# A change to a kernel

A Trainium2 kernel in Tile for eight cores. Each change is traced through the code before it is run; then its result is given, and at the end why.

## The inputs

From the reference program:

~~~python
kernel_name = 'mk_flamingo_gated_d2_seqx_r4_0f6c3f'
~~~

The reference program's inputs, by name, type and shape, before any split over the cores:

~~~text
x: bfloat16 [4, 1024, 256]
ctx_1024: bfloat16 [4, 77, 256]
g_xattn: bfloat16 [2]
g_ffn: bfloat16 [2]
L0_xattn_wq: bfloat16 [256, 256]
L0_xattn_bq: bfloat16 [256]
L0_xattn_wk: bfloat16 [256, 256]
L0_xattn_bk: bfloat16 [256]
L0_xattn_wv: bfloat16 [256, 256]
L0_xattn_bv: bfloat16 [256]
L0_xattn_wo: bfloat16 [256, 256]
L0_xattn_bo: bfloat16 [256]
L0_ffn_w1_w: bfloat16 [1024, 256]
L0_ffn_w1_s: bfloat16 [1024]
L0_ffn_w2_w: bfloat16 [1024, 256]
L0_ffn_w2_s: bfloat16 [1024]
L0_ffn_h1_w: bfloat16 [1024, 1024]
L0_ffn_h1_s: bfloat16 [1024]
L0_ffn_h2_w: bfloat16 [1024, 1024]
L0_ffn_h2_s: bfloat16 [1024]
L0_ffn_w3_w: bfloat16 [256, 1024]
L0_ffn_w3_s: bfloat16 [256]
L1_xattn_ln_scale: bfloat16 [256]
L1_xattn_ln_bias: bfloat16 [256]
L1_xattn_Wq: bfloat16 [256, 512]
L1_xattn_Wkv: bfloat16 [256, 1024]
L1_xattn_Wo: bfloat16 [512, 256]
L1_ffn_Wq: bfloat16 [256, 512]
L1_ffn_Wkv: bfloat16 [256, 1024]
L1_ffn_Ws: bfloat16 [256, 8]
L1_ffn_Wo: bfloat16 [8, 64, 256]
L1_ffn_bo: bfloat16 [8, 256]
~~~

## The kernel

This version passes the check below. Parts that the changes do not touch are left out, as marked.

~~~python
import numpy as np
import ml_dtypes
from concourse import bass, mybir
from concourse.libnrt import (
    PhysicalAddress,
    get_dma_mask_from_physical,
    logical_to_physical_core_id,
)
ACT = mybir.ActivationFunctionType
OP = mybir.AluOpType
BF = mybir.dt.bfloat16
F32 = mybir.dt.float32
EPS = 1e-5
NK = 77
# ... lines 15 to 21 left out
def pair_transfers(arm, sem, pieces):
# ... lines 23 to 30 left out
    for i, (dst, src) in enumerate(pieces):
        sel = sum(1 << e for e in engines[i * per : (i + 1) * per])
        out.append(
# ... lines 34 to 40 left out
    return out, per * len(pieces)
class Tile:
    def __init__(self, k, pool, shape, dt, name, tag=None, bufs=None):
        self.k, self.pool, self.shape, self.dt, self.name, self.tag, self.bufs = k, pool, shape, dt, name, tag, bufs
        self.real = None
    def alloc(self):
        if self.real is None:
            kw = {} if self.tag is None else dict(tag=self.tag, bufs=self.bufs)
# ... lines 49 to 54 stand in the diff
class Schedule:
    HOP = 0.2
    TABLE = 1.3
    PENALTY = 0.5
    WINDOW, PHASE, DUTY, SLOW = 3.4133, 1.69, 3200, 1.625
    FILL = 256
    def __init__(self):
        self.ops, self.last, self.readers, self.rank = [], {}, {}, 0
        self.filler, self.fill_end = None, 0.0
        self.immediate = False
    def op(self, ways, fn=None, reads=(), writes=(), table=None, lat=0.0, after=(), name="", soft=False):
        if not isinstance(ways, dict):
            ways = {ways[0]: (ways[1], fn)}
        tiles = []
        for key in list(reads) + list(writes):
            t = key[0] if isinstance(key, tuple) else key
            if isinstance(t, Tile) and t not in tiles:
                tiles.append(t)
        if self.immediate:
            for t in tiles:
                t.alloc()
            next(iter(ways.values()))[1]()
            return None
        o = Op()
        o.ways, o.prio, o.table, o.lat, o.name, o.soft = ways, self.rank, table, lat, name, soft
        o.deps, o.succ, o.end = set(after), [], None
        for key in reads:
            if key in self.last:
                o.deps.add(self.last[key])
            self.readers.setdefault(key, []).append(o)
        for key in writes:
            if key in self.last:
                o.deps.add(self.last[key])
            o.deps.update(r for r in self.readers.get(key, ()) if r is not o)
            self.readers[key] = []
            self.last[key] = o
        o.uses = [t for t in tiles if t.tag is not None]
        self.ops.append(o)
        return o
    def plan(self, slots):
        free = dict(slots)
        for i, o in enumerate(self.ops):
            o.n, o.ready, o.succ = len(o.deps), 0.0, []
            for d in o.deps:
                d.succ.append(o)
        avail = {"PE": 0.0, "ACT": 0.0, "DVE": 0.0, "POOL": 0.0, "SP": 0.0, "TIME": 0.0}
# ... lines 101 to 103 left out
        table = "exp"
        gelus = sum(o.table == "gelu" for o in self.ops)
        ready = [o for o in self.ops if o.n == 0]
        left = {}
        for o in self.ops:
            for t in o.uses:
                left[t] = left.get(t, 0) + 1
        releases, held = [], set()
        time, done, order = 0.0, 0, []
        index = {o: i for i, o in enumerate(self.ops)}
        while done < len(self.ops):
# ... lines 115 to 119 left out
            for o in ready:
                if o.ready > time + 1e-9 or (o.soft and table != "exp" and gelus):
                    continue
                need = {}
                for t in o.uses:
# ... lines 125 to 128 left out
                for e, (cost, _) in o.ways.items():
                    if avail[e] > time + 1e-9:
                        continue
                    key = (o.prio, index[o])
                    if e == "ACT" and o.table and o.table != table:
                        key = (o.prio + self.PENALTY, index[o])
                        cost += self.TABLE
                    if len(o.ways) > 1:
                        key = key + (0 if e in PREFER else 1,)
                    if best is None or key < best[0]:
                        best = (key, o, e, cost)
            if best is None:
# ... lines 141 to 144 left out
                ):
# ... lines 146 to 148 left out
                    order.append((time, "PE", self.filler))
# ... lines 150 to 153 left out
                if not nxt:
                    stuck = [(o.name, [t.tag for t in o.uses]) for o in ready][:20]
                    raise RuntimeError(f"no order found: {free} {stuck}")
                time = min(nxt)
                continue
            _, o, e, cost = best
            ready.remove(o)
            if e == "ACT" and o.table:
                table = o.table
                gelus -= o.table == "gelu"
            for t in o.uses:
                if t not in held:
                    held.add(t)
# ... lines 167 to 173 left out
            order.append((time, e, o))
            for t in o.uses:
                left[t] -= 1
                if left[t] == 0:
                    releases.append((end + self.HOP, t.tag))
            for s in o.succ:
                s.n -= 1
                same = len(s.ways) == 1 and e in s.ways and o.lat == 0.0
                s.ready = max(s.ready, end + (0.06 if same else self.HOP))
                if s.n == 0:
                    ready.append(s)
            done += 1
# ... lines 186 to 205 stand in the diff
    return (n + 62) / 1200.0 + (0.09 if scaled else 0.0)
def dve(n, mode=1):
    return 0.065 + n / (960.0 * mode)
class Kernel:
    BANK = 512
    GROUPS = [[0],[1],[2],[3]]
    ORDER = [
        "A2", "A3", "C0", "E0", "last old", "A1", "L", "A0", "C3", "B1", "B0", "own old", "W1", "C2", "C1",
        "B2", "E1", "Q2", "B3", "E2", "Q3", "W2", "own new", "last new", "Q0", "part", "Q1", "W3",
    ]
    def __init__(self, tc, ins, outs):
        self.tc, self.nc = tc, tc.nc
        self.ins = {k: v[:] for k, v in ins.items()}
        self.outs = [o[:] for o in outs]
        self.NG = len(self.GROUPS)
        self.GS = [128 * len(g) for g in self.GROUPS]
        self.group = {b: (g, i) for g, bs in enumerate(self.GROUPS) for i, b in enumerate(bs)}
        self.safe = False
        self.serial = 0
    def run(self):
        tc = self.tc
        with (
            tc.sbuf_pool(name="w", bufs=1) as wp,
            tc.sbuf_pool(name="act", bufs=1) as ap,
            tc.sbuf_pool(name="rot", bufs=2) as rp,
            tc.psum_pool(name="ps2", bufs=2) as p2,
            tc.psum_pool(name="ps1", bufs=4) as p1,
# ... lines 233 to 239 stand in the diff
            with tc.If(flag > 0):
                self.safe = self.S.immediate = True
                self.network()
    def rot(self, shape, dt, tag, bufs):
        self.serial += 1
        if tag.endswith("_256"):
            bufs = min(bufs, self.GS.count(256))
        if tag.startswith("h_"):
            tag, bufs = "h" + tag[2:], 3 if tag == "h_256" else 4
        self.slots[tag] = bufs
        pool = "fp" if tag[0] == "h" else "rp"
        return Tile(self, lambda: getattr(self, pool), shape, dt, f"{tag}_{self.serial}", tag, bufs)
    def ps(self, shape, dt):
        self.serial += 1
        self.slots["mm"] = 4
        return Tile(self, lambda: self.p1, shape, dt, f"mm_{self.serial}", "mm", 4)
    def ps2(self, shape, dt):
        self.serial += 1
        self.slots["s2"] = 2
        return Tile(self, lambda: self.p2, shape, dt, f"s2_{self.serial}", "s2", 2)
    def keep(self, pool, shape, dt, name):
        t = Tile(self, lambda: pool, shape, dt, name)
        t.alloc()
        return t
    def rank(self, stage):
        self.S.rank = self.ORDER.index(stage)
    def network(self):
        tc, S = self.tc, self.S
        self.slots = {}
# ... lines 269 to 275 stand in the diff
            self.persistent()
        S.rank = 0
        for g in range(self.NG):
            self.rank(f"A{g}")
            self.xattn0(g)
        if not self.safe:
            self.rank("L")
            self.prep_late()
        self.scale_ffn()
        for g in range(self.NG):
            self.rank(f"B{g}")
            self.ffn0(g)
            if g == 0:
                S.op(("POOL", 1.0), self.enter, reads=[self.xr[1][0]], writes=["coll"], name="coll")
        S.op(("TIME", 0.0), self.swap, reads=["ffn"], writes=["pd"], after=self.ffn_last, name="swap")
        for g in range(self.NG):
# ... lines 292 to 295 left out
            S.op(
                ("POOL", 1.0), lambda g=g: self.exchange(g),
# ... lines 298 to 300 left out
        if self.safe:
            S.rank = 0
        self.attn()
        if not self.safe:
# ... lines 305 to 309 left out
    def fill(self):
        t = self.ps([128, 256], F32)
        t.alloc()
        self.nc.tensor.matmul(t[:], lhsT=self.idle[:, 0:128], rhs=self.idle[:], start=True, stop=True)
    def enter(self):
        nc, t = self.nc, self.kT[1][0]
        nc.gpsimd.tensor_copy(t[:, 0, 0:1], self.xr[1][0][:, 0:1])
        shared = [t[:] for t in self.kT[1] + self.v[1] + self.every]
        self.coll = self.tc.collective(replica_groups=GROUP, shared_outs=shared, sems=self.NG + 4)
        self.cc = self.coll.__enter__()
    def swap(self):
        self.ffn_cm.__exit__(None, None, None)
        self.pd_cm = self.tc.sbuf_pool(name="pd_safe" if self.safe else "pd", bufs=1)
# ... lines 323 to 330 stand in the diff
        t = self.keep(self.wp, [128, k, n], BF, name.replace("L1_", "n_"))
        src = self.ins[name]
        if len(src.shape) == 3:
# ... lines 334 to 341 stand in the diff
        xv = ins["x"][0].rearrange("(b p) d -> p b d", p=128)
        nc.sync.dma_start(out=self.x[:, 0:2, :], in_=xv[:, 0:2, :])
        self.ident = keep(wp, [128, 128], BF, "ident")
        ident = nc.inline_tensor(np.eye(128).astype(ml_dtypes.bfloat16), name="ident_c")
        nc.sync.dma_start(out=self.ident[:], in_=ident[:])
        self.ctx = keep(wp, [NK, 256], BF, "ctx")
        nc.scalar.dma_start(out=self.ctx[:], in_=ins["ctx_1024"][0])
        self.ones = keep(wp, [1, 256], BF, "ones")
# ... lines 350 to 357 stand in the diff
        self.mask = keep(wp, [128, 2], F32, "mask")
        mask = nc.inline_tensor(np.stack([1 - m, m], 1).astype(np.float32), name="mask_c")
        for i, name in ((1, "bq"), (0, "bk"), (2, "bv")):
# ... lines 361 to 368 stand in the diff
            self.S.op(("POOL", 0.55), lambda: nc.gpsimd.dma_start(out=out, in_=src), writes=[key], lat=3.0, name="load")
        late(self.gb[:, 0:2], ins["g_xattn"].partition_broadcast(128), self.gb)
        late(self.gb[:, 2:4], ins["g_ffn"].partition_broadcast(128), (self.gb, 1))
        self.vec = keep(wp, [4, 128], BF, "vec")
        r = 0
        for name in ("L1_xattn_ln_scale", "L1_xattn_ln_bias"):
            n = ins[name].shape[0] // 128
            nc.sync.dma_start(out=self.vec[r : r + n, :], in_=ins[name].rearrange("(m p) -> m p", p=128))
            r += n
        self.loaded(2.5, (self.x, 0), (self.x, 1))
        self.loaded(3.0, self.ident, self.ctx)
        self.loaded(4.2, self.wqT, self.rowb)
        self.loaded(4.7, self.wkT, self.mask)
        self.loaded(5.2, (self.x, 2), (self.x, 3))
        self.loaded(6.0, self.wvT)
        self.loaded(7.0, self.woT)
        self.loaded(9.0, self.vec)
    def load_ffn(self):
# ... lines 387 to 406 stand in the diff
            self.Wq1 = self.rows("L1_xattn_Wq", 2, 512)
            self.Wo1 = self.rows("L1_xattn_Wo", 4, 256)
            self.Wkv2 = self.rows("L1_ffn_Wkv", 2, 1024)
            self.Wq2 = self.rows("L1_ffn_Wq", 2, 512)
            self.Ws = self.rows("L1_ffn_Ws", 2, 8)
            self.Wo2 = self.rows("L1_ffn_Wo", 4, 256)
            self.bo2 = self.keep(self.wp, [8, 256], BF, "bo2")
            self.nc.sync.dma_start(out=self.bo2[:], in_=self.ins["L1_ffn_bo"][:, :])
            self.loaded(11.5, *[(self.w1T, k) for k in range(2)], s1)
            self.loaded(13.5, *[(self.w2T, k) for k in range(2)], s2)
            self.loaded(21.5, *[(self.h1T, k) for k in range(8)], s3)
            self.loaded(29.5, *[(self.h2T, k) for k in range(8)], s4)
            self.loaded(31.5, *[(self.w3T, k) for k in range(8)], s5)
# ... lines 420 to 422 left out
    def scale_ffn(self):
        nc, S = self.nc, self.S
        for stage, name, w in (
            ("W1", "w1", self.w1T), ("W1", "w2", self.w2T), ("W2", "h1", self.h1T), ("W3", "h2", self.h2T), ("W3", "w3", self.w3T),
        ):
            self.rank(stage)
            s = self.ws[f"L0_ffn_{name}_s"]
            n = 256 if name == "w3" else 1024
            for k in range(2 if name in ("w1", "w2") else 8):
                def mul(eng, k=k, w=w, s=s):
                    eng.tensor_tensor(w[:, k, :], w[:, k, :], s[:], op=OP.mult)
                ways = {"DVE": (dve(n, 2), lambda mul=mul: mul(nc.vector))}
                if name[0] != "w" or name == "w3":
                    ways["POOL"] = (0.05 + n / 500.0, lambda mul=mul: mul(nc.gpsimd))
                S.op(ways, reads=[(w, k), s], writes=[(w, k)])
# ... lines 438 to 445 stand in the diff
        nc.gpsimd.memset(self.v1[:, :, 64:65], 1.0)
        self.tg = keep(wp, [128, 4], F32, "tg")
        self.ctxT = keep(wp, [128, 2, 80], BF, "ctxT")
        self.k0 = [keep(wp, [128, 2, 80], BF, f"k0_{e}") for e in range(2)]
        self.k1 = keep(wp, [128, 4, 80], BF, "k1")
        self.vf = keep(wp, [128, 4], F32, "vf")
        self.xr = [[keep(ap, [128, 256], F32, f"x{s}_{b}") for b in range(4)] for s in range(2)]
        self.xr.append(self.xr[0])
        self.kT = [[keep(ap, [128, 4, GS[g]], BF, f"kT{s}_{g}") for g in range(NG)] for s in range(2)]
        self.v = [[keep(ap, [128, GS[g] // 128, 8, 65], BF, f"v{s}_{g}") for g in range(NG)] for s in range(2)]
        for g in range(NG):
            nc.gpsimd.memset(self.v[0][g][:, :, :, 64:65], 1.0)
        self.qT = [keep(ap, [128, 4, GS[g]], BF, f"qT2_{g}") for g in range(NG)]
        self.sc = [keep(ap, [128, 8], F32, f"sc{b}") for b in range(4)]
        self.scT = [keep(ap, [8, 128], BF, f"scT{b}") for b in range(4)]
        self.ob = [keep(ap, [128, 8, 64], BF, f"ob2_{b}") for b in range(4)]
        self.oT = [keep(ap, [128, 4, 128], BF, f"oT2_{b}") for b in range(4)]
        self.y = [keep(ap, [128, 258], BF, f"y{b}") for b in range(4)]
        self.every = [keep(ap, [128, 8, 258 if b == 3 else 256], BF, f"every{b}") for b in range(4)]
        self.rz = keep(ap, [128, 128], F32, "rz")
# ... lines 466 to 468 left out
    def copy(self, out, inp, n, reads, writes, speed=1, scale=None):
        nc = self.nc
        def a():
            if scale is None:
                nc.scalar.activation(out(), inp(), ACT.Copy)
            else:
                nc.scalar.activation(out(), inp(), ACT.Copy, scale=scale)
        def v():
            if scale is None:
                nc.vector.tensor_copy(out(), inp())
            else:
                nc.vector.tensor_scalar(out(), inp(), scale, None, OP.mult)
        return self.S.op({"DVE": (dve(n, speed), v), "ACT": (act(n), a)}, reads=reads, writes=writes, name="copy")
    def prep_k0(self):
        nc, S = self.nc, self.S
# ... lines 484 to 490 left out
        def k():
            for f in range(2):
                sl = slice(f * 128, (f + 1) * 128)
                for k in range(2):
                    nc.tensor.matmul(pk[:, f, :], lhsT=self.wkT[:, k, sl], rhs=self.ctxT[:, k, 0:NK], start=k == 0, stop=False)
                nc.tensor.matmul(pk[:, f, :], lhsT=self.rowb[:, 0, sl], rhs=self.ones[:, 0:NK], start=False, stop=True)
        S.op(("PE", 0.3), k, reads=[self.ctxT, self.wkT, self.rowb], writes=[pk])
        def m():
            for e in range(2):
                nc.vector.tensor_scalar(self.k0[e][:, :, 0:NK], pk[:], self.mask[:, e : e + 1], None, OP.mult)
        S.op(("DVE", 0.57), m, reads=[pk, self.mask], writes=self.k0)
    def prep_v0(self):
        nc, S = self.nc, self.S
        pv = self.ps([NK, 256], F32)
        def v():
            for k in range(2):
                nc.tensor.matmul(pv[:], lhsT=self.ctxT[:, k, 0:NK], rhs=self.wvT[:, k, :], start=k == 0, stop=False)
            nc.tensor.matmul(pv[:], lhsT=self.ones[:, 0:NK], rhs=self.rowb[:, 2, :], start=False, stop=True)
        S.op(("PE", 0.4), v, reads=[self.ctxT, self.wvT, self.rowb], writes=[pv])
        self.copy(lambda: self.v0[:, :, 0:16], lambda: pv[:].rearrange("p (h d) -> p h d", h=16), 256, [pv], [self.v0])
        S.op(("ACT", 0.1), lambda: nc.scalar.activation(self.tg[:], self.gb[:], ACT.Tanh), reads=[self.gb, (self.gb, 1)], writes=[self.tg])
    def prep_late(self):
# ... lines 513 to 519 stand in the diff
            for m in range(4):
                for k in range(2):
                    nc.tensor.matmul(
                        pk[:, m, :], lhsT=self.Wkv1[:, k, m * 128 : (m + 1) * 128],
                        rhs=self.ctxT[:, k, 0:NK], start=k == 0, stop=k == 1,
                    )
        S.op(("PE", 0.35), k1, reads=[self.Wkv1, self.ctxT], writes=[pk])
        self.copy(lambda: self.k1[:, :, 0:NK], lambda: pk[:], 4 * NK, [pk], [self.k1])
        pw = self.ps([NK, 512], F32)
        def v1():
            for k in range(2):
                nc.tensor.matmul(
                    pw[:], lhsT=self.ctxT[:, k, 0:NK], rhs=self.Wkv1[:, k, 512:1024], start=k == 0, stop=k == 1
                )
        S.op(("PE", 0.53), v1, reads=[self.Wkv1, self.ctxT], writes=[pw])
        self.copy(lambda: self.v1[:, :, 0:64], lambda: pw[:].rearrange("p (h d) -> p h d", h=8), 512, [pw], [self.v1])
# ... lines 536 to 552 stand in the diff
            S.op(
                ("DVE", 0.325 if f32 else 0.256),
                lambda xn=xn, mv=mv, src=src: nc.vector.tensor_scalar(
                    xn[:], src(), mv[:, 0:1], mv[:, 3:4], OP.subtract, OP.mult
                ),
                reads=[key, mv, (mv, "r")], writes=[xn],
            )
            pt = self.ps([128, 2, 128], BF)
            def tr(xn=xn, pt=pt):
                for k in range(2):
                    nc.tensor.transpose(pt[:, k, :], xn[:, k * 128 : (k + 1) * 128], self.ident[:])
            S.op(("PE", 0.13), tr, reads=[xn, self.ident], writes=[pt])
            sl = slice(i * 128, (i + 1) * 128)
            if not affine:
                self.copy(lambda xT=xT, sl=sl: xT[:, :, sl], lambda pt=pt: pt[:], 256, [pt], [(xT, i)], speed=2)
            else:
                def aff(pt=pt, sl=sl):
                    for k in range(2):
                        nc.vector.tensor_scalar(
                            xT[:, k, sl], pt[:, k, :], self.lns[:, k : k + 1], self.lnb[:, k : k + 1], OP.mult, OP.add
                        )
                S.op(("DVE", 0.36), aff, reads=[pt, self.vf], writes=[(xT, i)])
# ... lines 575 to 577 left out
    def xattn0(self, g):
        nc, S, GS = self.nc, self.S, self.GS[g]
        first = g == 0 and not self.safe
        xT = self.normT(g, [((self.x, b), lambda b=b: self.x[:, b, :]) for b in self.GROUPS[g]], "xT0", f32=False)
        qT = self.rot([128, 2, GS], BF, f"qT0_{GS}", 2)
        for f in range(2):
            pq = self.ps([128, GS], F32)
            def q(f=f, pq=pq):
                sl = slice(f * 128, (f + 1) * 128)
                for k in range(2):
                    nc.tensor.matmul(pq[:], lhsT=self.wqT[:, k, sl], rhs=xT[:, k, :], start=k == 0, stop=False)
                nc.tensor.matmul(pq[:], lhsT=self.rowb[:, 1, sl], rhs=self.ones[:, 0:GS], start=False, stop=True)
            S.op(("PE", 3 * mm(GS)), q, reads=[self.wqT, self.rowb] + self.parts(xT, g), writes=[pq])
            self.copy(lambda f=f: qT[:, f, :], lambda pq=pq: pq[:], GS, [pq], [(qT, f)], scale=0.25)
        if first:
            self.prep_k0()
        P = None if self.safe else self.rot([128, 2, 2, 2, 2, GS], BF, f"P0_{GS}", 2)
        nf = 256 // GS
        for f0 in range(0, 0 if self.safe else 2, nf):
            s = [self.ps2([NK, 2, nf, 2, GS], F32) for _ in range(2)]
# ... lines 598 to 606 left out
            for t in range(2):
                def ex(f0=f0, s=s, t=t):
                    if nf == 1:
                        nc.scalar.activation(P[0:NK, t, :, f0, :, :], s[t][:, :, 0, :, :], ACT.Exp)
                    else:
                        nc.scalar.activation(
                            P[0:NK, t].rearrange("p b f e q -> p (b f e q)"), s[t][:].rearrange("p b f e q -> p (b f e q)"), ACT.Exp
                        )
                S.op(("ACT", act(1024)), ex, reads=[s[t]], writes=[(P, f0, t)], table="exp")
        if first:
            self.prep_v0()
        for i, b in enumerate(self.GROUPS[g]):
            ob = self.rot([128, 16, 16], BF, "ob0", 2)
            if self.safe:
                heads = []
                for h in range(16):
                    f, j, e = h // 8, h // 2 % 4, h % 2
                    r = slice(32 * j, 32 * j + 32)
                    heads.append((qT[r, f, i * 128 : (i + 1) * 128], [self.k0[e][r, f, 0:NK]], [self.v0[:, h, :]]))
                ob.alloc()
                self.safe_rows(ob, heads, 16)
            else:
                o = self.ps([128, 16, 17], F32)
                def av(o=o, i=i):
                    for h in range(16):
                        f, t, bb, e = h // 8, h // 4 % 2, h // 2 % 2, h % 2
                        nc.tensor.matmul(
                            o[:, h, :], lhsT=P[0:NK, t, bb, f, e, i * 128 : (i + 1) * 128],
                            rhs=self.v0[:, h, :], start=True, stop=True,
                        )
                S.op(
                    ("PE", 0.42), av, reads=[self.v0] + [(P, f0, t) for f0 in range(0, 2, nf) for t in range(2)], writes=[o]
                )
                def nz(o=o, b=b, ob=ob):
                    nc.vector.reciprocal(self.rz0[b], o[:, :, 16])
                    nc.vector.tensor_tensor(
                        ob[:], o[:, :, 0:16], self.rz0[b].unsqueeze(2).broadcast_to([128, 16, 16]), op=OP.mult
                    )
                S.op(("DVE", 0.63), nz, reads=[o], writes=[ob, (self.rz, b)])
# ... lines 646 to 654 left out
            def wo(oT=oT, pr=pr):
                for k in range(2):
                    nc.tensor.matmul(pr[:], lhsT=oT[:, k, :], rhs=self.woT[:, k, :], start=k == 0, stop=False)
                nc.tensor.matmul(pr[:], lhsT=self.ones[:, 0:128], rhs=self.rowb[:, 3, :], start=False, stop=True)
            S.op(("PE", 3 * mm(256)), wo, reads=[oT, self.woT, self.rowb], writes=[pr])
            S.op(
                ("DVE", 0.396),
                lambda pr=pr, b=b: nc.vector.scalar_tensor_tensor(
                    out=self.xr[0][b][:], in0=pr[:], scalar=self.tg[:, 0:1], in1=self.x[:, b, :], op0=OP.mult, op1=OP.add
# ... lines 664 to 666 left out
    def ffn0(self, g):
        nc, S, GS = self.nc, self.S, self.GS[g]
# ... lines 669 to 672 left out
        for m0 in range(0, 8, share):
            bank = self.ps([128, share, 2, GS], F32)
            for m in range(m0, m0 + share):
                def w12(m=m, bank=bank, m0=m0):
                    for j, w in enumerate((self.w1T, self.w2T)):
# ... lines 678 to 682 left out
                last = S.op(
                    ("PE", 4 * mm(GS)), w12, reads=[(w, k) for k in range(2) for w in (self.w1T, self.w2T)] + self.parts(xT, g), writes=[bank], name=f"B1{m}"
# ... lines 685 to 687 left out
            S.op(
                ("ACT", act(256)),
                lambda bank=bank, t=t: nc.scalar.activation(t[:], bank[:, :, 0, :], ACT.Tanh, scale=0.5),
# ... lines 691 to 693 left out
            S.op(
                ("DVE", dve(256)),
                lambda bank=bank, t=t, z=z: nc.vector.scalar_tensor_tensor(
                    out=z[:], in0=t[:], scalar=1.0, in1=bank[:, :, 0, :], op0=OP.add, op1=OP.mult
# ... lines 698 to 700 left out
            S.op(
                ("DVE", dve(256) + 0.06),
                lambda bank=bank, z=z, h=h, m0=m0: nc.vector.tensor_tensor(
                    h[:, m0 : m0 + share, :], z[:], bank[:, :, 1, :], op=OP.mult
# ... lines 705 to 707 left out
        for w, s in ((self.h1T, 0.5), (self.h2T, 1.0)):
            h2 = self.rot([128, 8, GS], BF, f"h_{GS}", 3 if GS == 256 else 4)
            prev = [last] if last is not None else []
            for m0 in range(0, 8, self.BANK // GS):
                ms = range(m0, m0 + self.BANK // GS)
                bank = self.ps([128, len(ms), GS], F32)
                for m in ms:
                    for half in range(2):
# ... lines 716 to 725 left out
                        prev = [last] if last is not None else []
                S.op(
                    ("ACT", act(len(ms) * GS)),
                    lambda bank=bank, h2=h2, s=s, ms=ms: nc.scalar.activation(
                        h2[:, ms.start : ms.stop, :], bank[:], ACT.Gelu, scale=s
                    ),
                    reads=[bank], writes=[(h2, m) for m in ms], table="gelu",
# ... lines 733 to 735 left out
        for i, b in enumerate(self.GROUPS[g]):
            pr = self.ps([128, 256], F32)
            for half in range(2):
# ... lines 739 to 743 left out
                o = S.op(
                    ("PE", 4 * mm(256)), w3, reads=[(h, k) for k in range(4 * half, 4 * half + 4)] + [(self.w3T, k) for k in range(8)],
                    writes=[pr], after=[last] if last is not None else [], name="w3",
                )
                if o is not None:
                    self.ffn_last.append(o)
            S.op(
                ("DVE", 0.396),
                lambda pr=pr, b=b: nc.vector.scalar_tensor_tensor(
                    out=self.xr[1][b][:], in0=pr[:], scalar=self.tg[:, 2:3], in1=self.xr[0][b][:], op0=OP.mult, op1=OP.add
# ... lines 754 to 756 left out
    def project(self, g, xT, w, off, dst, key):
        nc, S, GS = self.nc, self.S, self.GS[g]
        nm = 512 // GS
        for m0 in range(0, 4, nm):
            pq = self.ps([128, nm, GS], F32)
            def q(m0=m0, pq=pq):
                for j in range(nm):
                    at = off + (m0 + j) * 128
                    for k in range(2):
                        nc.tensor.matmul(pq[:, j, :], lhsT=w[:, k, at : at + 128], rhs=xT[:, k, :], start=k == 0, stop=k == 1)
            S.op(("PE", 2 * nm * mm(GS)), q, reads=[w] + self.parts(xT, g), writes=[pq])
            self.copy(
                lambda m0=m0: dst[:, m0 : m0 + nm, :], lambda pq=pq: pq[:], 512, [pq], [(key, m) for m in range(m0, m0 + nm)]
            )
    def xattn1(self, g):
        nc, S, GS = self.nc, self.S, self.GS[g]
        xT = self.normT(
            g, [(self.xr[1][b], lambda b=b: self.xr[1][b][:]) for b in self.GROUPS[g]], "xT2", affine=True, double=True
# ... lines 775 to 778 left out
        P = None if self.safe else self.rot([NK, 2, 4, GS], BF, f"P1_{GS}", 2)
        exps = []
        for m0 in range(0, 0 if self.safe else 4, nm):
# ... lines 782 to 790 left out
            exps.append((m0, s, o))
        for m0, s, _ in exps:
            S.op(
                ("ACT", act(1024)),
                lambda m0=m0, s=s: nc.scalar.activation(P[:, :, m0 : m0 + nm, :], s[:], ACT.Exp, scale=0.125),
                reads=[s], writes=[(P, m) for m in range(m0, m0 + nm)], table="exp", after=[e[2] for e in exps],
            )
        for i, b in enumerate(self.GROUPS[g]):
            ob = self.rot([128, 8, 64], BF, "ob1", 2)
            if self.safe:
                heads = []
                for h in range(8):
                    r = slice(64 * (h % 2), 64 * (h % 2) + 64)
                    heads.append((qT[r, h // 2, i * 128 : (i + 1) * 128], [self.k1[r, h // 2, 0:NK]], [self.v1[:, h, :]]))
                ob.alloc()
                self.safe_rows(ob, heads, 64, scale=0.125)
            oT = self.rot([128, 4, 128], BF, "oT1", 2)
            for hh in range(2):
                if not self.safe:
                    o = self.ps([128, 4, 65], F32)
                    def av(o=o, hh=hh, i=i):
                        for q in range(4):
                            h = 4 * hh + q
                            nc.tensor.matmul(
                                o[:, q, :], lhsT=P[:, h % 2, h // 2, i * 128 : (i + 1) * 128], rhs=self.v1[:, h, :],
                                start=True, stop=True,
                            )
                    S.op(("PE", 0.14), av, reads=[self.v1, (P, 2 * hh), (P, 2 * hh + 1)], writes=[o])
                    def nz(o=o, hh=hh, b=b, ob=ob):
                        rz = self.rz1[b][:, 4 * hh : 4 * hh + 4]
                        nc.vector.reciprocal(rz, o[:, :, 64])
                        nc.vector.tensor_tensor(
                            ob[:, 4 * hh : 4 * hh + 4, :], o[:, :, 0:64], rz.unsqueeze(2).broadcast_to([128, 4, 64]), op=OP.mult
                        )
                    S.op(("DVE", 0.55), nz, reads=[o], writes=[(ob, hh), (self.rz, 4 + b, hh)])
# ... lines 826 to 839 left out
            S.op(
                ("DVE", 0.396),
                lambda pr=pr, b=b: nc.vector.scalar_tensor_tensor(
                    out=self.xr[2][b][:], in0=pr[:], scalar=self.tg[:, 1:2], in1=self.xr[1][b][:], op0=OP.mult, op1=OP.add
# ... lines 844 to 846 left out
    def qkv(self, g):
        nc, S = self.nc, self.S
        xT = self.normT(g, [(self.xr[2][b], lambda b=b: self.xr[2][b][:]) for b in self.GROUPS[g]], "xT3")
        self.project(g, xT, self.Wkv2, 0, self.kT[0][g], self.kT[0][g])
        for i, b in enumerate(self.GROUPS[g]):
            pv = self.ps([128, 512], F32)
            def v(i=i, pv=pv):
                for k in range(2):
                    nc.tensor.matmul(
                        pv[:], lhsT=xT[:, k, i * 128 : (i + 1) * 128], rhs=self.Wkv2[:, k, 512:1024], start=k == 0, stop=k == 1
                    )
            S.op(("PE", 0.53), v, reads=[(xT, i), self.Wkv2], writes=[pv])
            self.copy(
                lambda i=i: self.v[0][g][:, i, :, 0:64], lambda pv=pv: pv[:].rearrange("p (h d) -> p h d", h=8), 512,
                [pv], [(self.v[0][g], i)],
            )
        self.project(g, xT, self.Wq2, 0, self.qT[g], self.qT[g])
        for i, b in enumerate(self.GROUPS[g]):
# ... lines 865 to 873 left out
            S.op(("DVE", 0.25), top, reads=[pl], writes=[lg])
            S.op(
                ("ACT", 0.1), lambda lg=lg: nc.scalar.activation(lg[:, 16:24], lg[:, 0:8], ACT.Tanh, scale=0.5),
# ... lines 877 to 879 left out
            def gate(lg=lg, b=b, sb=sb):
                nc.vector.tensor_scalar(lg[:, 24:32], lg[:, 16:24], 1.0, 0.5, OP.add, OP.mult)
                nc.vector.scalar_tensor_tensor(
                    out=self.sc[b][:], in0=lg[:, 0:8], scalar=lg[:, 10:11], in1=lg[:, 24:32], op0=OP.is_ge, op1=OP.mult
                )
                nc.vector.tensor_copy(sb[:], self.sc[b][:])
            S.op(("DVE", 0.4), gate, reads=[lg, (lg, "t")], writes=[self.sc[b], sb])
# ... lines 887 to 890 left out
        cc = self.cc
# ... lines 892 to 897 left out
        cc.wait_inc(sem, inc, acquire=[self.kT[1][g][:], self.v[1][g][:]])
# ... lines 899 to 908 left out
    def scores(self, p, qbs, kbs, soft=False):
        nc, S = self.nc, self.S
# ... lines 911 to 913 left out
        for at in range(0, len(kbs), per):
            part = kbs[at : at + per]
            s = self.ps2([128, 2, 512], F32)
            def sc(part=part, s=s):
                for i, (sd, kb) in enumerate(part):
# ... lines 919 to 921 left out
                        w = 128 * len(mine)
                        for r in range(2):
                            nc.tensor.matmul(
                                s[:, r, i * n + q0 : i * n + q0 + w], lhsT=self.kblock(sd, kb, p, r),
                                rhs=self.qT[g][64 * r : 64 * r + 64, p, i0 : i0 + w], start=True, stop=True,
                            )
            w = n * len(part)
            S.op(
# ... lines 930 to 945 stand in the diff
    def weigh(self, pp, b, keys, o):
        for h in range(4):
            for n, kb in enumerate(keys):
                P, u, at = self.P[2 * pp + h // 2, b, kb]
                self.nc.tensor.matmul(
                    o[:, h, :], lhsT=P[:, u, h % 2, at : at + 128], rhs=self.vblock(*kb, 4 * pp + h),
                    start=n == 0, stop=n == len(keys) - 1,
                )
    def weighed(self, pp, b, keys):
        o = self.ps([128, 4, 65], F32)
        probs = list({self.P[p, b, kb][:2]: 0 for kb in keys for p in (2 * pp, 2 * pp + 1)})
# ... lines 957 to 960 left out
    def values_part(self, pp, b, keys):
        o = self.weighed(pp, b, keys)
        self.serial += 1
        part = Tile(self, lambda: self.pd, [128, 4, 65], F32, f"part_{self.serial}")
        def out():
            part.alloc()
            return part[:]
        self.copy(out, lambda: o[:], 260, [o, "pd"], [part])
        self.part[pp, b] = part
    def values(self, pp, b, keys):
        nc, S = self.nc, self.S
# ... lines 972 to 974 left out
        hs = slice(4 * pp, 4 * pp + 4)
        def nz():
            rz = self.rz2[b][:, hs]
            nc.vector.tensor_tensor(part[:], part[:], o[:], op=OP.add)
            nc.vector.reciprocal(rz, part[:, :, 64])
            nc.vector.tensor_tensor(gz[:], rz, self.sc[b][:, hs], op=OP.mult)
        S.op(("DVE", 0.75), nz, reads=[o, part, self.sc[b]], writes=[part, gz, (self.rz, 8 + b, pp)])
        def mul(eng):
            eng.tensor_tensor(
                self.ob[b][:, hs, :], part[:, :, 0:64], gz[:].unsqueeze(2).broadcast_to([128, 4, 64]), op=OP.mult
            )
        S.op(
            {"DVE": (0.335, lambda: mul(nc.vector)), "POOL": (0.66, lambda: mul(nc.gpsimd))},
# ... lines 988 to 990 left out
        nc, S = self.nc, self.S
# ... lines 992 to 998 left out
    def finish_block(self, b):
        nc, S = self.nc, self.S
# ... lines 1001 to 1008 left out
        def res():
            nc.vector.scalar_tensor_tensor(
                out=self.y[b][:, 0:256], in0=pr[:], scalar=self.tg[:, 3:4], in1=self.xr[2][b][:], op0=OP.mult, op1=OP.add
            )
        S.op(("DVE", 0.396), res, reads=[pr, self.tg, self.xr[2][b]], writes=[self.y[b]])
        reads = [self.y[b]]
        if b == 3:
            S.op(
                ("DVE", 0.99), lambda: self.check(self.y[3]),
                reads=[(self.rz, 8 + c, pp) for c in range(4) for pp in range(2)], writes=["check"],
            )
            reads.append("check")
        S.op(("POOL", 0.6), lambda: self.gather(b), reads=reads, writes=[("Y", b)], name="gather")
        S.op(("SP", 1.46), lambda: None, reads=[("Y", b)], writes=[("Z", b)], lat=2.0, name="arrive")
        S.op(("SP", 1.56), lambda: None, reads=[("Z", b)], writes=[("W", b)], lat=2.0, name="store")
    def attn(self):
        if self.safe:
            for b in range(4):
                g, i = self.group[b]
                heads = []
                for h in range(8):
                    r = slice(64 * (h % 2), 64 * (h % 2) + 64)
                    heads.append((
                        self.qT[g][r, h // 2, i * 128 : (i + 1) * 128],
                        [self.kT[s][c][r, h // 2, :] for s in range(2) for c in range(self.NG)],
                        [self.vblock(s, kb, h) for s in range(2) for kb in range(4)],
                    ))
                self.safe_rows(self.ob[b], heads, 64, self.sc[b], scale=0.125)
                for pp in range(2):
                    self.outT(pp, b)
                self.finish_block(b)
            return
        self.P, self.early = {}, []
# ... lines 1042 to 1048 stand in the diff
            self.rank(f"E{g}")
            for p in range(4):
                if seen:
                    self.scores(p, seen, [(s, b) for s in range(2) for b in new], soft=True)
                self.scores(p, new, [(s, b) for s in range(2) for b in seen + new], soft=True)
            seen = seen + new
        new = self.GROUPS[-1]
        self.rank("own old")
# ... lines 1057 to 1083 left out
    def gather(self, b):
        cc = self.cc
        sem, every = cc.sems[self.NG + b], self.every[b]
        cc.remote_dma_broadcast_einops(
            every[:], self.y[b][:, 0 : every.shape[-1]], remote_sem=sem, repeat="R p f -> S p R f"
        )
        cc.wait_inc(sem, 16, acquire=[every[:]])
        out = self.outs[0].rearrange("b s d -> (b s) d").rearrange("(r b p) d -> b p r d", r=8, p=128)
        self.nc.sync.dma_start(out=out[b], in_=every[:, :, 0:256])
    def check(self, y):
        nc, rp = self.nc, self.rp
        lo = rp.tile([128, 128], F32, name="chk_lo", bufs=1)
        nc.vector.tensor_scalar(lo[:, 0:128], self.rz[:], LOW, None, OP.is_ge)
        n = rp.tile([128, 1], F32, name="chk_n", bufs=1)
        nc.vector.scalar_tensor_tensor(
            out=lo[:, 0:128], in0=self.rz[:], scalar=HIGH, in1=lo[:, 0:128], op0=OP.is_le, op1=OP.mult
        )
        nc.vector.reduce_sum(n[:], lo[:, 0:128], axis=mybir.AxisListType.X)
        nc.vector.tensor_scalar(y[:, 256:258], n[:].broadcast_to([128, 2]), -1.0, 128.0, OP.mult, OP.add)
    def unsafe(self):
        nc, wp = self.nc, self.wp
        bad = wp.tile([128, 1], BF, name="bad")
# ... lines 1106 to 1109 left out
        worst = wp.tile([1, 1], F32, name="worst")
        nc.vector.reduce_max(worst[:], pb[:], axis=mybir.AxisListType.X)
        flag = wp.tile([1, 1], mybir.dt.int32, name="flag")
        nc.vector.tensor_copy(flag[:], worst[:])
        return nc.values_load(flag[:], min_val=0, max_val=128)
    def safe_head(self, q, ks, vs, scale):
        nc, rp = self.nc, self.rp
        n = sum(k.shape[-1] for k in ks)
        s = self.p2.tile([128, 1024], F32, name="safe_s", tag="s2", bufs=2)
        at = 0
        for k in ks:
            w = k.shape[-1]
            nc.tensor.matmul(s[:, at : at + w], lhsT=q, rhs=k, start=True, stop=True)
            at += w
        nm = rp.tile([128, 1], F32, name="safe_nm")
        nc.vector.reduce_max(nm[:], s[:, 0:n], axis=mybir.AxisListType.X)
        nc.vector.tensor_scalar(nm[:], nm[:], -scale, None, OP.mult)
        P = rp.tile([128, 1024], BF, name="safe_P", tag="P0_256", bufs=1)
        nc.scalar.activation(P[:, 0:n], s[:, 0:n], ACT.Exp, bias=nm[:], scale=scale)
        o = self.p1.tile([128, vs[0].shape[-1]], F32, name="safe_o", tag="mm", bufs=4)
        at = 0
        for i, v in enumerate(vs):
            w = v.shape[0]
            pt = self.p1.tile([128, 128], BF, name="safe_pt", tag="mm", bufs=4)
            nc.tensor.transpose(pt[0:w, :], P[:, at : at + w], self.ident[:])
# ... lines 1135 to 1137 left out
            at += w
        return o
    def safe_rows(self, ob, heads, d, gate=None, scale=1.0):
        nc, rp = self.nc, self.rp
        for h, (q, ks, vs) in enumerate(heads):
            o = self.safe_head(q, ks, vs, scale)
            rz = rp.tile([128, 1], F32, name="safe_rz")
            nc.vector.reciprocal(rz[:], o[:, d : d + 1])
            if gate is not None:
                nc.vector.tensor_tensor(rz[:], rz[:], gate[:, h : h + 1], op=OP.mult)
            nc.vector.tensor_scalar(ob[:, h, :], o[:, 0:d], rz[:], None, OP.mult)
def kernel(tc, ins, outs):
    Kernel(tc, ins, outs).run()
~~~

## The check

Each version is built for the chip and then run in the instruction-level simulator with its race detector on. The run must end, and the outputs must be finite and agree with the reference within bounds. A version can fail by a data race, a semaphore race, a deadlock, NaN or inf, wrong values, a read of memory that it has not written, or a refusal by the build. The simulator fills memory that was never written with NaN and refuses most reads of bytes that still belong to an earlier tile. Tile gives a tile its slot at its first write; tiles of one tag take their slots in the order in which the code first writes them, while other ready work may be reordered; a deadlock over slots is found when the kernel is built. The race detector takes semaphore waits and drains, with what follows from them, as order. Queue order serves between TensorE's matmuls and transposes, except in the row-tile case below; on another engine it does not order a compute instruction's write after an earlier compute instruction's read, whatever the distance. It also counts as data races, when nothing orders them, two engines on one PSUM bank and 32-partition quadrant, reads included; two matmuls from different row tiles of one tiling mode into one bank and quadrant; and two Pool instructions in which different Q7 cores both read or both write the same 16 partitions, the cores being counted from each operand's start partition. A wait on an engine's compute instruction covers its earlier compute instructions. Most reads of SBUF or PSUM bytes last written under another tensor's name are refused, padding included.

## Change 1, to the kernel above

~~~diff
--- before.py
+++ after.py
@@ -49,6 +49,13 @@
             self.real = self.pool().tile(self.shape, self.dt, name=self.name, **kw)
     def __getitem__(self, i):
         return self.real[i]
+class View:
+    def __init__(self, ap):
+        self.ap = ap
+    def __getitem__(self, i):
+        return self.ap if i == slice(None) else self.ap[i]
+    def alloc(self):
+        pass
 class Op:
     __slots__ = ("ways", "prio", "deps", "succ", "uses", "table", "lat", "n", "end", "name", "ready", "soft")
 PREFER = ("ACT", "POOL")
@@ -186,20 +193,13 @@
         self.order = order
         return max(o.end for o in self.ops)
     def emit(self):
-        ids = []
-        for t, e, o in self.order:
+        for _, e, o in self.order:
             if o is self.filler:
                 o()
                 continue
-            for tl in o.uses:
-                tl.alloc()
-            x = self.nc.next_id()
+            for t in o.uses:
+                t.alloc()
             o.ways[e][1]()
-            y = self.nc.next_id()
-            ids.append("%x" % x + "." + "%x" % (y - x))
-        z = " ".join(ids).split(" ")
-        for i in range(0, len(z), 9):
-            print("ROWS %d " % (i // 9) + " ".join(z[i : i + 9]))
 def mm(n):
     return max(0.026, n / 1950.0)
 def act(n, scaled=False):
@@ -233,7 +233,6 @@
         ):
             self.wp, self.ap, self.rp, self.p2, self.p1 = wp, ap, rp, p2, p1
             self.S = Schedule()
-            self.S.nc = self.nc
             with tc.manual_schedule():
                 self.network()
             flag = self.unsafe()
@@ -269,7 +268,10 @@
         sfx = "_safe" if self.safe else ""
         self.ffn_cm = tc.sbuf_pool(name="ffn" + sfx, bufs=1)
         self.fp = self.ffn_cm.__enter__()
-        if not self.safe:
+        if self.safe:
+            self.load_qk()
+            self.load_vo()
+        else:
             self.load()
         self.load_ffn()
         if not self.safe:
@@ -323,8 +325,19 @@
         self.pd = self.pd_cm.__enter__()
     def loaded(self, us, *keys):
         self.S.op(("TIME", 0.0), lambda: None, writes=list(keys), lat=us, name="load")
-    def rowsT(self, pool, name, rows, cols):
-        t = self.keep(pool, [128, cols // 128, rows], BF, name.replace("L0_", "t_") + ("_s" if self.safe else ""))
+    def zoned(self, at, shape, name):
+        n = shape[1] * (shape[2] if len(shape) == 3 else 1)
+        if self.safe:
+            return self.keep(self.fp, shape, BF, name + "_s")
+        ap = self.zone[:, at : at + n]
+        return View(ap.rearrange("p (k n) -> p k n", k=shape[1]) if len(shape) == 3 else ap)
+    def rowsT(self, pool, name, rows, cols, at=None):
+        shape = [128, cols // 128, rows]
+        label = name.replace("L0_", "t_")
+        if at is not None:
+            t = self.zoned(at, shape, label)
+        else:
+            t = self.keep(pool, shape, BF, label + ("_s" if self.safe else ""))
         self.nc.sync.dma_start_transpose(t[:], self.ins[name][:, :])
         return t
     def rows(self, name, k, n):
@@ -334,8 +347,15 @@
             src = src.rearrange("h d e -> (h d) e")
         self.nc.sync.dma_start(out=t[:], in_=src.rearrange("(k p) n -> p k n", p=128))
         return t
+    def load_qk(self):
+        self.wqT = self.rowsT(None, "L0_xattn_wq", 256, 256, 6144)
+        self.wkT = self.rowsT(None, "L0_xattn_wk", 256, 256, 6656)
+    def load_vo(self):
+        self.wvT = self.rowsT(None, "L0_xattn_wv", 256, 256, 7168)
+        self.woT = self.rowsT(None, "L0_xattn_wo", 256, 256, 7680)
     def load(self):
         nc, ins, wp, keep = self.nc, self.ins, self.wp, self.keep
+        self.zone = keep(wp, [128, 8192], BF, "zone")
         self.idle = keep(wp, [128, 256], BF, "idle")
         nc.vector.memset(self.idle[:], 1.0)
         self.x = keep(wp, [128, 4, 256], BF, "x_in")
@@ -350,8 +370,7 @@
         nc.vector.memset(self.ones[:], 1.0)
         warm = keep(wp, [1, 1], F32, "warm")
         nc.scalar.activation(warm[:], self.ones[:, 0:1], ACT.Exp)
-        self.wqT = self.rowsT(wp, "L0_xattn_wq", 256, 256)
-        self.wkT = self.rowsT(wp, "L0_xattn_wk", 256, 256)
+        self.load_qk()
         nc.sync.dma_start(out=self.x[:, 2:4, :], in_=xv[:, 2:4, :])
         self.rowb = keep(wp, [1, 4, 256], BF, "rowb")
         m = (np.arange(128) // 16) % 2
@@ -361,8 +380,7 @@
             nc.gpsimd.dma_start(out=self.rowb[:, i, :], in_=ins["L0_xattn_" + name].unsqueeze(0))
             if i == 0:
                 nc.gpsimd.dma_start(out=self.mask[:], in_=mask[:])
-        self.wvT = self.rowsT(wp, "L0_xattn_wv", 256, 256)
-        self.woT = self.rowsT(wp, "L0_xattn_wo", 256, 256)
+        self.load_vo()
         nc.sync.dma_start(out=self.rowb[:, 3, :], in_=ins["L0_xattn_bo"].unsqueeze(0))
         self.gb = keep(wp, [128, 4], BF, "gb")
         def late(out, src, key):
@@ -387,20 +405,24 @@
         fp = self.fp
         sfx = "_s" if self.safe else ""
         self.ws = {}
-        def scale(name):
-            n = self.ins[name].shape[0]
-            t = self.keep(fp, [128, n], BF, name.replace("L0_", "b_") + sfx)
+        def scale(name, n, at=None):
+            label = name.replace("L0_", "b_")
+            t = self.keep(fp, [128, n], BF, label + sfx) if at is None else self.zoned(at, [128, n], label)
             self.nc.sync.dma_start(out=t[:], in_=self.ins[name].partition_broadcast(128))
             self.ws[name] = t
             return t
-        s1, s2 = scale("L0_ffn_w1_s"), scale("L0_ffn_w2_s")
-        self.w1T = self.rowsT(fp, "L0_ffn_w1_w", 1024, 256)
-        self.w2T = self.rowsT(fp, "L0_ffn_w2_w", 1024, 256)
-        s3 = scale("L0_ffn_h1_s")
+        s1, s2 = scale("L0_ffn_w1_s", 1024, 4096), scale("L0_ffn_w2_s", 1024, 5120)
+        self.w1T = self.rowsT(fp, "L0_ffn_w1_w", 1024, 256, 0)
+        self.w2T = self.rowsT(fp, "L0_ffn_w2_w", 1024, 256, 2048)
+        self.units = [
+            [(self.w1T, 0)], [(self.w1T, 1)], [(self.w2T, 0)], [(self.w2T, 1)], [s1], [s2],
+            [self.wqT, self.wkT], [self.wvT, self.woT],
+        ]
+        s3 = scale("L0_ffn_h1_s", 1024)
         self.h1T = self.rowsT(fp, "L0_ffn_h1_w", 1024, 1024)
-        s4 = scale("L0_ffn_h2_s")
+        s4 = scale("L0_ffn_h2_s", 1024)
         self.h2T = self.rowsT(fp, "L0_ffn_h2_w", 1024, 1024)
-        s5 = scale("L0_ffn_w3_s")
+        s5 = scale("L0_ffn_w3_s", 256)
         self.w3T = self.rowsT(fp, "L0_ffn_w3_w", 256, 1024)
         if not self.safe:
             self.Wkv1 = self.rows("L1_xattn_Wkv", 2, 1024)
@@ -438,8 +460,6 @@
     def persistent(self):
         nc, wp, ap, keep = self.nc, self.wp, self.ap, self.keep
         NG, GS = self.NG, self.GS
-        self.nhalf = keep(wp, [128, 4], F32, "nhalf")
-        nc.gpsimd.memset(self.nhalf[:], -0.5)
         self.v0 = keep(wp, [NK, 16, 17], BF, "v0")
         nc.vector.memset(self.v0[:], 1.0)
         self.v1 = keep(wp, [NK, 8, 65], BF, "v1")
@@ -513,7 +533,10 @@
         nc, S = self.nc, self.S
         pv = self.ps([128, 4], BF)
         S.op(("PE", 0.07), lambda: nc.tensor.transpose(pv[:], self.vec[:], self.ident[0:4, 0:4]), reads=[self.vec], writes=[pv])
-        S.op(("DVE", 0.08), lambda: nc.vector.tensor_copy(self.vf[:], pv[:]), reads=[pv], writes=[self.vf])
+        def d():
+            nc.vector.tensor_scalar(self.vf[:, 0:2], pv[:, 0:2], (1.0 + EPS) ** -0.5, None, OP.mult)
+            nc.vector.tensor_copy(self.vf[:, 2:4], pv[:, 2:4])
+        S.op(("DVE", 0.2), d, reads=[pv], writes=[self.vf])
         self.lns, self.lnb = self.vf[:, 0:2], self.vf[:, 2:4]
         pk = self.ps([128, 4, NK], F32)
         def k1():
@@ -536,17 +559,16 @@
     def normT(self, g, srcs, tag, affine=False, double=False, f32=True):
         nc, S = self.nc, self.S
         xT = self.rot([128, 2, self.GS[g]], BF, f"{tag}_{self.GS[g]}", 2)
-        a, b = (1.0 + EPS, EPS * EPS) if double else (1.0, EPS)
+        eps = EPS * EPS / (1.0 + EPS) if double else EPS
         for i, (key, src) in enumerate(srcs):
             st, mv = self.rot([128, 6], F32, "st", 6), self.rot([128, 4], F32, "mv", 6)
             def stats(st=st, mv=mv, src=src):
                 nc.vector.bn_stats(st[:], src())
                 nc.vector.bn_aggr(mv[:, 0:2], st[:])
-                nc.vector.tensor_scalar(mv[:, 2:3], mv[:, 1:2], a, b, OP.mult, OP.add)
-            S.op(("DVE", 0.73), stats, reads=[key], writes=[st, mv])
+            S.op(("DVE", 0.60), stats, reads=[key], writes=[st, mv])
             S.op(
                 ("POOL", 0.51),
-                lambda mv=mv: nc.gpsimd.tensor_tensor(mv[:, 3:4], mv[:, 2:3], self.nhalf[:, 0:1], op=OP.pow),
+                lambda mv=mv: nc.gpsimd.tensor_scalar(mv[:, 3:4], mv[:, 1:2], eps, -0.5, OP.add, OP.pow),
                 reads=[mv], writes=[(mv, "r")],
             )
             xn = self.rot([128, 256], BF, "xn", 4)
@@ -930,16 +952,16 @@
                 ("PE", 0.1 + mm(w)), sc, reads=self.kkeys(p, part) + [(self.qT[g], p) for g in qgs], writes=[s], soft=soft,
             )
             if self.early:
-                P, u = self.early.pop(0)
+                P, u, covers = self.early.pop(0)
                 reads = [s]
             else:
                 self.serial += 1
                 P, u = Tile(self, lambda: self.pd, [128, 1, 2, w], BF, f"P2_{self.serial}"), 0
-                reads = ["pd", s]
+                reads, covers = ["pd", s], []
             def ex(P=P, s=s, w=w, u=u):
                 P.alloc()
                 nc.scalar.activation(P[:, u, :, 0:w], s[:, :, 0:w], ACT.Exp, scale=0.125)
-            S.op(("ACT", act(2 * w)), ex, reads=reads, writes=[(P, u)], table="exp")
+            S.op(("ACT", act(2 * w)), ex, reads=reads, writes=[(P, u)] + covers, table="exp")
             for i, kb in enumerate(part):
                 for j, qb in enumerate(qbs):
                     self.P[p, qb, kb] = (P, u, i * n + j * 128)
@@ -1042,7 +1064,10 @@
         for tag, units in (("P0_256", 4), ("P0_128", 2)):
             for _ in range(self.slots.get(tag, 0)):
                 t = self.rot([128, units, 2, 512], BF, tag, 2)
-                self.early += [(t, u) for u in range(units)]
+                self.early += [(t, u, []) for u in range(units)]
+        for i, covers in enumerate(self.units):
+            ap = self.zone[:, 1024 * i : 1024 * i + 1024]
+            self.early.append((View(ap.rearrange("p (u r n) -> p u r n", u=1, r=2)), 0, covers))
         seen = []
         for g in range(self.NG - 1):
             new = self.GROUPS[g]
~~~

### Trace

1. The hunks in order.
   - A `View` wraps an AP.
   - `emit` loses its `next_id` printing, and `S.nc` goes.
   - The safe branch of `network` now calls `load_qk`/`load_vo`.
   - `zoned` and `rowsT(..., at)` place weights in `zone` (`[128, 8192]` BF, 16384 B) or, in safe mode, in `fp`.
   - `load` makes `zone`; wq/wk/wv/wo sit at 6144, 6656, 7168 and 7680.
   - `load_ffn` puts w1T at 0, w2T at 2048, s1 at 4096 and s2 at 5120, and defines `units`.
   - `nhalf` is removed.
   - `prep_late` folds `(1+EPS)**-0.5` into the scale.
   - `normT` drops column 2 of `mv` and uses a Pool `tensor_scalar` with add and pow.
   - `scores` takes `covers`.
   - `attn` adds eight zone views to `early`.

2. `emit`: `for _, e, o in self.order` unpacks three fields, matching `order.append((time, e, o))` and the filler's triple. `S.nc` was used only by the removed lines. Tiles still allocate before the closure. Nothing computational is removed.

3. Does `View` satisfy every use?
   - `t[:]` compares equal to `slice(None)` and returns the AP. `w[:, k, :]` passes a tuple, so the AP is indexed.
   - As a key it hashes by identity.
   - In `op`, `isinstance(t, Tile)` is false, so `uses` never asks for its `tag`.
   - `ex` calls `P.alloc()`, which exists.
   - `P[:, u, :, 0:w]` with u = 0 indexes the `p u r n` view. `weigh` reads `P[:, u, h % 2, at : at + 128]`, four dims.

   All forms are served.

4. Are the units on the right bytes?
   - w1T has shape `[128, 2, 1024]` at 0: k = 0 covers 0:1024 and k = 1 covers 1024:2048, which are units 0 and 1.
   - w2T at 2048 gives units 2 and 3. s1 at 4096 is unit 4; s2 at 5120 is unit 5.
   - wq, 2*256 = 512 elements at 6144, and wk at 6656 make unit 6 (6144:7168).
   - wv at 7168 and wo at 7680 make unit 7, ending at 8192.

   The view holds 1*2*512 = 1024 elements. No overlap and no overrun.

5. Could an exp overwrite a weight before its last reader is emitted?
   - The exp writes `[(P, u)] + covers`, and `op` adds `self.last[key]` and every reader of each cover key.
   - w12 reads `[(w, k) for k in range(2) for w in (self.w1T, self.w2T)]`, exactly units 0 to 3.
   - The scaling reads `(w, k), s`, covering units 4 and 5.
   - `q` reads `self.wqT`, `k` reads `self.wkT`, `v` reads `self.wvT`, and `wo` reads `self.woT`.
   - `attn` is built after all these, so every reader of all four groups is registered.

   Emission therefore follows them. Physically, `zone` is one tile and Tile places the semaphores for PE or DVE read against ACT write from that order. No unordered pair appears.

6. Loading order: `zone` is allocated by `keep` early in `load`, before `load_qk`, and `load_ffn` runs after `load`. The DMAs are traced before `emit`. Transposes stay on `nc.sync`, one stream; destinations start at multiples of 1024 B, so the 32-byte rule the Trainium skill states for transposes holds.

7. Which scores take which buffers?
   - Two `P0_128` tiles give four `(t, u)` pairs, popped first.
   - E0, `new = [0]`, p = 0..3: one call each with two key blocks, w = 256. Four pops.
   - E1, `seen = [0]`, `new = [1]`: per p, one score with w = 256 and one with four keys, w = 512. Eight pops, all zone units.
   - E2 finds `early` empty, gets `covers = []` and uses `pd`.

   Each exp writes 0:w of all 128 partitions, and `at` stays within w (at most 384+128 = 512). No unwritten column is read, and all zone bytes stay under one tensor name.

8. Can the planner get stuck? An E1 score holds an `s2` slot until its exp, which, depending on its zone unit, can wait for w12 of B3 or `wo` of A3. A3 needs `s2` too. Formerly the E1 exp read `"pd"`, written by `swap`, which comes after B3's w3; that already includes w12 of B3 and `wo` of A3. A2 and A3 lead `ORDER`. The scoring lines that choose slots are partly left out, so the exact timeline cannot be replayed; the printed dependencies add no cycle.

9. Safe branch: by then `zone` holds probabilities.
   - `load_qk` and `load_vo` reload all four matrices into the safe `fp` under `_s` names, and `zoned` does likewise for w1, w2, s1 and s2. `scale_ffn` rescales the reloaded ones.
   - `k0` and `v0` are kept from the first run (`first` is false), so safe rows still have them.
   - `units` is rebuilt but not used, since safe `attn` returns early.

   No safe read reaches `zone`.

10. Space.
   - The normal FFN phase is unchanged: wp gains 12288 B and ffn loses 12288. The `pd` phase loses eight tiles of up to 2048 B.
   - The safe phase grows 16384. wp is about 42816 B, ap about 57376. Safe ffn is 8704 + 8192 + 32768 + 4096 + 4096 = 57856, plus `h` 8192. That is about 166240 B.
   - rp, from visible tags (`P0_128` 8192, `P1_128` 4096, `xn` 2048, `ob1`/`oT1` 4096, the rest small), is roughly 35 KiB.

   About 202000 of about 212800 B; some tags are in left-out lines, so the total is approximate but not close.

11. `normT` algebra: (var + e²/(1+e))^-0.5 times (1+e)^-0.5 equals ((1+e)var + e²)^-0.5. The only printed `double=True` call also has `affine=True`, so the factor enters through `lns`. `vec` rows 0 and 1 are scale, so `vf[:, 0:2]` is right; columns 2:4 are copied. The BF16 effect is negligible. `mv[:, 2:3]` is written by nobody now and read by nobody: xn uses columns 0 and 3.

12. Is the Pool `tensor_scalar` legal? Operands are SBUF, `[128, 1]` F32, scalars immediate, so the PSUM ban does not apply. The earlier Pool `tensor_tensor` ran `OP.pow`; for the tensor-scalar form on Pool the Trainium skill does not say. The input comes from `bn_aggr` on DVE, a tracked dependency through `reads=[mv]`; each core reads and writes its own 16 partitions. `nhalf` has no other printed user. This stays a small residual doubt.

13. `prep_late`: two DVE ops read `pv` (PSUM, one tensor input each) and write disjoint halves of `vf`. One bank, one engine, and the PE write is ordered by the semaphore. Legal.

14. Weighing. No fault was followed to the end. The riskiest new access is the exp into zone units over live weights, closed by `writes=[(P, u)] + covers` with matching keys. Residual doubts are Pool add-then-pow and the unseen planner lines. The forecast is that this version passes.

Verdict before the run: it passes the check (chance of passing: 83 in 100).

### Result

The version was refused by the build.

~~~text
AssertionError: tensor_scalar on nc.gpsimd: op0=add and op1=pow must each be one of bypass, add, subtract, mult, max, min, is_equal, is_gt, is_ge, is_le, is_lt, the Pool engine's TENSOR_SCALAR op set (neuron-cc: NCC_IXCG966 "Instruction engine check failed (Pool)"; a bit-vector op pair is a Vector-engine-only form there, NCC_IBIR766). not_equal and the bit-vector ops run on nc.vector.tensor_scalar; divide, pow, mod and abs_max on neither engine's tensor_scalar
~~~

## Trying a fix

The build refuses a `tensor_scalar` on `nc.gpsimd` with op0=add and op1=pow: each op must be in Pool's TENSOR_SCALAR set, which has add but not pow. The only such line is in `normT`, where the change wrote `nc.gpsimd.tensor_scalar(mv[:, 3:4], mv[:, 1:2], eps, -0.5, OP.add, OP.pow)`. Step 12 left this form as a doubt. Before the change DVE did the scaling and add, and Pool raised the result through `tensor_tensor` with `OP.pow` against `nhalf`, which built. The message denies pow to `tensor_scalar` on both engines, so moving the instruction to `nc.vector` is no cure. A repair has to supply the sum by an allowed op and the power by the two-tensor form. Both stay on Pool, so DVE remains relieved and the folded `eps` stands; `nhalf` must return.

~~~diff
--- before.py
+++ after.py
@@ -461,4 +461,6 @@
         nc, wp, ap, keep = self.nc, self.wp, self.ap, self.keep
         NG, GS = self.NG, self.GS
+        self.nhalf = keep(wp, [128, 4], F32, "nhalf")
+        nc.gpsimd.memset(self.nhalf[:], -0.5)
         self.v0 = keep(wp, [NK, 16, 17], BF, "v0")
         nc.vector.memset(self.v0[:], 1.0)
@@ -567,7 +569,9 @@
                 nc.vector.bn_aggr(mv[:, 0:2], st[:])
             S.op(("DVE", 0.60), stats, reads=[key], writes=[st, mv])
-            S.op(
-                ("POOL", 0.51),
-                lambda mv=mv: nc.gpsimd.tensor_scalar(mv[:, 3:4], mv[:, 1:2], eps, -0.5, OP.add, OP.pow),
+            def root(mv=mv):
+                nc.gpsimd.tensor_scalar(mv[:, 2:3], mv[:, 1:2], eps, None, OP.add)
+                nc.gpsimd.tensor_tensor(mv[:, 3:4], mv[:, 2:3], self.nhalf[:, 0:1], op=OP.pow)
+            S.op(
+                ("POOL", 1.02), root,
                 reads=[mv], writes=[(mv, "r")],
             )
~~~

Pool's `tensor_scalar` now uses add alone, which the message admits, and pow is back in the form that the first version built. Tile orders the power's read of `mv[:, 2:3]` after the add, and each Q7 core stays on its own partitions. `nhalf` costs 16 bytes a partition before padding, against roughly 11000 spare. The new risks are the planner's order under the Pool cost of 1.02, and a fault in the zone views that the early refusal hid. Chance of passing: 82 in 100.

The patched version passed the check.

The run confirms that the build accepts Pool's add and the separate two-tensor power, and the check shows no second fault; the patched version was not run on a chip. The patch cures the fault for the check. It gives up the single Pool instruction and the removal of `nhalf`, while DVE keeps one instruction fewer per block. "The only such line" was read from the printed lines; the accepted build shows that no left-out line it built carries the refused form. "A repair has to" use the two-tensor power is too strict: for an inverse square root the Trainium skill's ScalarE page names VectorE's reciprocal followed by a `Sqrt` ACTIVATE. The planner cost 1.02 is an estimate that no run isolated.

## Why change 1 failed

An ALU op has to be in the op set of the instruction form and engine that carry it, and one op outside the set is enough for a refusal. The rule comes from the build's message. Before the change the lines kept within it: the add ran on DVE, and Pool's power took its exponent from a memset tile.

On a chip. The build refuses this version, so no program exists and nothing reaches a chip.

The trace in hindsight. Step 12 reached the deciding line and left it open as "a small residual doubt". It judged legality by operand memory and immediates, and let the power in Pool's `tensor_tensor` stand near the new form. The printed code showed that add and power had been kept apart, with a memset tile `nhalf` just to supply -0.5 as a tensor. A constant tile where an immediate would do hints that the immediate form was unavailable; it is no proof. The exact op set appears only in the message.

Steps 2 to 9 named no second fault, and the patched version keeps those hunks. Step 14 is false in its forecast: it ranked the exp into the zone units as the riskiest access, though that access stands unchanged in the patched version.

To carry over. When a change moves an ALU op to another instruction form or another engine, such as `pow` from Pool `tensor_tensor` to Pool `tensor_scalar`, check every op of the instruction against the op set of that form on that engine; a constant tile being removed in favour of an immediate is one place to look.
